# A change to a kernel

A Trainium2 kernel in raw Bass. Each change is traced through the code before it is run; then its result is given, and at the end why.

## The inputs

From the reference program:

~~~python
kernel_name = 'mk_seq_preln_d2_jaxref_r8_9f8cfd'
~~~

The reference program's inputs, by name, type and shape:

~~~text
L0_attn_x: float32 [4, 512, 256]
L0_attn_q_kernel: float32 [16, 256, 128]
L0_attn_kv_kernel: float32 [2, 8, 256, 128]
L0_attn_out_kernel: float32 [16, 128, 256]
L0_attn_q_norm_scale: float32 [128]
L0_attn_k_norm_scale: float32 [128]
L0_ffn_gate_w: float32 [16, 256]
L0_ffn_w1: float32 [16, 352, 256]
L0_ffn_w2: float32 [16, 256, 176]
L0_ffn_shared_w1: float32 [704, 256]
L0_ffn_shared_w2: float32 [256, 352]
L1_attn_Wq: float32 [256, 256]
L1_attn_Wk: float32 [256, 256]
L1_attn_Wv: float32 [256, 256]
L1_attn_Wo: float32 [256, 256]
L1_attn_bo: float32 [256]
L1_ffn_w1: float32 [1024, 256]
L1_ffn_b1: float32 [1024]
L1_ffn_w2: float32 [256, 1024]
L1_ffn_b2: float32 [256]
~~~

## The kernel

This version passes the check below. Parts that the changes do not touch are left out, as marked.

~~~python
from contextlib import ExitStack
import concourse.bass as bass
from concourse import mybir
F32 = mybir.dt.float32
F32R = mybir.dt.float32r
BF16 = mybir.dt.bfloat16
ALU = mybir.AluOpType
ACT = mybir.ActivationFunctionType
AX = mybir.AxisListType
P = 128
BATCHES, SEQ, D = 4, 512, 256
TT = SEQ // P
KT = D // P
NTILES = BATCHES * TT
LN_EPS = 1e-5
HEADS0, KV0, HD0 = 16, 8, 128
RMS_EPS = 1e-6
ATTN_SCALE0 = 0.08838834764831845
GROUPS = KV0
STEPS = GROUPS * TT
RAW_RING, QK_RING, PROB_RING = 9, 4, 3
LAST_LAG = 8
EXPERTS, INTER, TOP_K, SHARED = 16, 176, 6, 352
FEATS = EXPERTS * INTER + SHARED
FT = -(-FEATS // P)
PIECE = 32
HEADS1, HD1 = 16, 16
PAIRS = HEADS1 // 2
C_CHUNKS = PAIRS // 2 + 1
C_CHUNK = 2 * 2 * KT * P
VW = 32
MAX_ROW = 48
SCALE1 = 0.25
DFF = 1024
HT = DFF // P
H_RING = 3
ROUTE, ROUTED = 22, 16
SG_RING = 3
QUANT_EPS = 1e-8
def build(nc, dram, out):
    with ExitStack() as ctx:
        def sem(name):
            return ctx.enter_context(nc.semaphore(name))
        def sb(name, shape, dt=F32, where=None):
            return (where or ctx).enter_context(nc.sbuf_tensor(name, shape, dt))
        ps = ctx.enter_context(nc.psum_tensor("ps", [P, 8, 512], F32))
        x_res = sb("x_res", [P, NTILES, D])
# ... lines 48 to 56 left out
        ident = sb("ident", [P, P])
# ... lines 58 to 120 left out
        bo1 = sb("bo1", [P, D], where=part_c)
# ... lines 122 to 133 left out
        oT1 = sb("oT1", [P, 2, SEQ], where=part_c)
        oinv = sb("oinv", [P, 2, TT, 4], where=part_c)
        otok = sb("otok", [P, TT, D], where=part_c)
        oTn = sb("oTn", [P, KT, SEQ], where=part_c)
# ... lines 138 to 199 left out
        m_turned, qsm_ready = sem("m_turned"), sem("qsm_ready")
        st_ready, p1_ready = sem("st_ready"), sem("p1_ready")
        o1_ready, oT1_kept, o1_turned = sem("o1_ready"), sem("oT1_kept"), sem("o1_turned")
        o1_inv, o1_normed = sem("o1_inv"), sem("o1_normed")
        on_turned, oTn_ready, out1_ready = sem("on_turned"), sem("oTn_ready"), sem("out1_ready")
        out1_summed, out1_added = sem("out1_summed"), sem("out1_added")
        quant_step, wabs_summed, quantized = sem("quant_step"), sem("wabs_summed"), sem("quantized")
        h_ready, h_act, h_high, h_split, h_used = (
            sem("h_ready"), sem("h_act"), sem("h_high"), sem("h_split"), sem("h_used"))
        block = ctx.enter_context(nc.Block())
        def wait(eng, s, value):
            if not (isinstance(value, int) and value <= 0):
                eng.wait_ge(s, value)
        HEADS_AT = {34: (0, 1), 35: (2,), 36: (3, 4), 37: (5,), 38: (6, 7), 39: (8,)}
        OLD_HEADS_AT = {0: (9, 10), 1: (11, 12), 2: (13,), 3: (14,), 4: (15,)}
        EARLY_TURNS = 3
        OLD_STEPS = 8
        def heads_next(n, new, old):
            if n == STEPS + LAST_LAG - 1:
                return (OLD_HEADS_AT[0], 0) if new else ((), 0)
            if n + 1 in HEADS_AT:
                return (HEADS_AT[n + 1], 0) if new else ((), 0)
            return (OLD_HEADS_AT.get(n + 1, ()), -1) if old else ((), 0)
# ... lines 223 to 225 left out
        def slot_age(j):
            age = 1
            while sg_slot(j - age) != sg_slot(j):
                age += 1
            return age
        C_ORDER = (0, C_CHUNKS - 1, *range(1, C_CHUNKS - 1))
        C_SPLIT_AT = {0: C_ORDER[1:3], 1: C_ORDER[3:]}
# ... lines 233 to 236 left out
        def _(sp):
            sp.dma_start(ident[:], dram["c_ident"]).then_inc(consts_loaded, 16)
            sp.dma_start(x_res[:, 0:TT, :], dram["x"][0].rearrange("(t p) d -> p t d", p=P)).then_inc(x_loaded, 16)
            for i in range(GROUPS):
                sp.dma_start(wqkv_in[:, i], dram["wqkv"][:, i]).then_inc(wqkv_loaded[i], 16)
# ... lines 242 to 263 left out
            for name, dst in (("wo1", wo1), ("c_vones", vones)):
                sp.dma_start(dst[:], dram[name]).then_inc(c_rest_loaded, 16)
            sp.dma_start(bo1[:], dram["bo1"].unsqueeze(0).to_broadcast((P, D))).then_inc(c_rest_loaded, 16)
            for name, dst in (("wm1", wm1), ("wm2", wm2), ("b1m", b1m), ("b2m", b2m)):
                sp.dma_start(dst[:], dram[name]).then_inc(wd_loaded, 16)
            for b in range(BATCHES):
                sp.wait_ge(y_added, (BATCHES + b + 1) * TT)
                sp.dma_start(out[b].rearrange("(t p) d -> p t d", p=P),
                             x_res[:, b * TT:(b + 1) * TT, :]).then_inc(out_stored, 16)
            sp.wait_ge(out_stored, 16 * BATCHES)
        @block.gpsimd
        def _(pool):
# ... lines 276 to 280 left out
            def rstd(i):
                pool.wait_ge(ln_var, i + 1)
                nc.gpsimd.tensor_tensor(ln_rs[:], ln_ve[:], minus_half[:, 0:TT], ALU.pow).then_inc(ln_rstd, 1)
            rstd(0)
            def attention_step(b, n, new, old):
                heads, back = heads_next(n, new, old)
                def split_weights(h):
                    pool.wait_ge(wo0_high, (b + back) * HEADS0 + h + 1)
                    nc.gpsimd.tensor_tensor(wo_parts[1][:, h % 2, :], wo0[:, h, :], wo_parts[0][:, h % 2, :],
                                            ALU.subtract).then_inc(wo0_split, 1)
# ... lines 291 to 294 left out
                if new and n < STEPS:
                    k, s = b * STEPS + n, n % 2
                    pool.wait_ge(summed, k + 1)
                    if n >= 2:
                        pool.wait_ge(qk_normed, k - 1)
                    nc.gpsimd.tensor_tensor(msq[:, s, :], ssum[:, s, :], eps_sum[:], ALU.add).then_inc(meaned, 1)
                    pool.wait_ge(meaned, k + 1)
                    nc.gpsimd.tensor_tensor(rms[:, s, :], msq[:, s, :], minus_half[:, 0:3],
                                            ALU.pow).then_inc(rms_ready, 1)
                    pool.wait_ge(roped, k + 1)
                    nc.gpsimd.tensor_tensor(rope1[:, s, :], rope1[:, s, :], rope2[:, s, :],
                                            ALU.add).then_inc(rotated, 1)
                for h in heads[1:2]:
                    split_weights(h)
# ... lines 309 to 320 left out
        def _(dve):
            V = nc.vector
            def x_tile(b, t):
                return x_res[:, bass.ds(b * TT + t, 1), :].rearrange("p a d -> p (a d)")
            def norm_stats(i, b):
                for t in range(TT):
                    V.bn_stats(bn_st[:, t, :], x_tile(b, t)).then_inc(ln_stats, 1)
                dve.wait_ge(ln_stats, i * TT + TT)
                V.memset(spare[:, 0:1], 0.0)
                for t in range(TT):
                    V.bn_aggr(bn_mv[:, t, :], bn_st[:, t, :]).then_inc(ln_aggr, 1)
                dve.wait_ge(ln_aggr, i * TT + TT)
                V.tensor_scalar(ln_ve[:], bn_mv[:, :, 1], LN_EPS, None, ALU.add).then_inc(ln_var, 1)
            def norm_apply(i, b):
                dve.wait_ge(ln_rstd, i + 1)
                dve.wait_ge(xn_turned, i * KT + 1)
                for t in range(TT):
                    V.tensor_scalar(xn[:, t, :], x_tile(b, t), bn_mv[:, t, 0:1], ln_rs[:, t:t + 1],
                                    ALU.subtract, ALU.mult).then_inc(xn_ready, 1)
            def split_xnT(i):
                for c in range(KT):
                    dve.wait_ge(xnT_high, i * KT + c + 1)
                    V.tensor_tensor(xnT[1][:, c, :], ps[:, c, :], xnT[0][:, c, :], ALU.subtract
                                    ).then_inc(xnT_ready, 1)
# ... lines 345 to 349 left out
            def split_wqkv(g):
                dve.wait_ge(wqkv_high, g + 1)
                V.tensor_tensor(*(w[:, g].rearrange("p c f -> p (c f)") for w in (wqkv[1], wqkv_in, wqkv[0])),
                                ALU.subtract).then_inc(wqkv_split, 1)
# ... lines 354 to 367 left out
            def attention_step(b, n, new, old):
                heads, back = heads_next(n, new, old)
                def split_head(h):
                    dve.wait_ge(enc_high, (b + back) * HEADS0 + h + 1)
                    V.tensor_tensor(enc_parts[1][h % 2][:], encT[:, h, :], enc_parts[0][h % 2][:],
                                    ALU.subtract).then_inc(enc_split, 1)
# ... lines 374 to 427 left out
                if old and n in (6, 7):
                    half = n - 6
                    dve.wait_ge(out0_ready, b * 2 - 1 + half)
                    for t in (2 * half, 2 * half + 1):
                        V.tensor_tensor(x_tile(b - 1, t), ps[:, 6 + half, (t % 2) * D:(t % 2 + 1) * D],
                                        x_tile(b - 1, t), ALU.add).then_inc(out0_added, 1)
                    if n == 7:
                        dve.wait_ge(out0_added, b * TT)
# ... lines 436 to 454 left out
                def link(ins, wait_now=True):
                    links[0] += 1
                    ins.then_inc(route_step, 1)
                    if wait_now:
                        dve.wait_ge(route_step, b * ROUTE + (4 + links[0]))
# ... lines 460 to 488 left out
            def add_half(b, half):
                dve.wait_ge(y_turned, b * 2 + half + 1)
                for t in (2 * half, 2 * half + 1):
                    V.tensor_tensor(x_tile(b, t), ps[:, 7, (t % 2) * D:(t % 2 + 1) * D], x_tile(b, t),
                                    ALU.add).then_inc(y_added, 1)
            def expert_step(b, j, new, old):
                if new and isinstance(b, int) and j + 2 < FT:
# ... lines 496 to 500 left out
                def gated():
                    dve.wait_ge(silu_ready, b * FT + j + 1)
                    s = sg_slot(j)
                    V.tensor_tensor(sg[:, s, :], ps[:, 2 + j % 2, :], sg[:, s, :], ALU.mult).then_inc(gated_ready, 1)
# ... lines 505 to 507 left out
                if m is not None and (new if m >= 0 else old):
# ... lines 509 to 517 left out
                    V.tensor_tensor(moe_act[1][:, m % FT % 2, :], sg[:, s, :], moe_act[0][:, m % FT % 2, :],
                                    ALU.subtract).then_inc(act_ready, 1)
                elif old and j == 2:
                    add_half(b - 1, 0)
                if new and j == 0:
# ... lines 523 to 529 left out
            def split_moe(j):
                dve.wait_ge(moe_high, j + 1)
                V.tensor_tensor(w1moe[1][:, j], w1_in[:, j % 2], w1moe[0][:, j], ALU.subtract)
                V.tensor_tensor(w2moe[1][:, j, :], w2_in[:, j % 2, :], w2moe[0][:, j, :], ALU.subtract
                                ).then_inc(moe_split, 1)
# ... lines 535 to 548 left out
            def split_chunk(q):
                dve.wait_ge(wc_high, C_ORDER.index(q) + 1)
                V.tensor_tensor(wc[1][:, q, :], wc_in[:, q, :], wc[0][:, q, :], ALU.subtract).then_inc(wc_split, 1)
            split_chunk(C_ORDER[0])
            def pair_step(b, n, new, old):
                kb, kq, i_next = b * PAIRS, b * (PAIRS // 2), b + 2 * BATCHES + 1
                valid = lambda m: new if m >= 0 else old
                for i in range(2 * TT):
                    if valid(n - 1):
                        m = n - 1
                        h, t = i // TT, i % TT
                        dve.wait_ge(s1_ready, (kb + m) * 2 * TT + i + 1)
                        col = 64 * h + MAX_ROW
                        V.tensor_reduce(nm1[:, m % 2, t, col:col + 1], ps[:, 2 + i % 2, :], AX.X, ALU.max,
                                        negate=True).then_inc(s1_max, 1)
                    if i == 0 and valid(n - 2):
                        m = n - 2
                        k = kb + m
                        dve.wait_ge(m_turned, k + 1)
                        if old or m >= 2:
                            dve.wait_ge(st_ready, (k - 1) * 2 * TT)
                        V.tensor_tensor(qsm[:, m % 2, :], ps[:, 7, :], qst[:, m % 2, :], ALU.add
                                        ).then_inc(qsm_ready, 1)
                    if i == 5 and new:
                        k = kb + n
                        dve.wait_ge(qk1_hi, 2 * (k + 1))
                        if old or n >= 2:
                            dve.wait_ge(qsm_ready, k - 1)
                        V.scalar_tensor_tensor(qst[:, n % 2, :], qhi[:, n % 2, :], stack[:, 0:1], ps[:, 0, :],
                                               ALU.mult, ALU.add).then_inc(qk1_stacked, 1)
                        if old or n >= 4:
                            dve.wait_ge(st_ready, (k - 3) * 2 * TT)
                        V.scalar_tensor_tensor(kst[:, n % 4, :], khi[:, n % 2, :], stack[:, 1:2], ps[:, 1, :],
                                               ALU.mult, ALU.add).then_inc(qk1_stacked, 1)
                    if i == 5 and n % 2 == 1 and valid((n - 5) // 2):
                        u = (n - 5) // 2
                        c0 = (u % (PAIRS // 2)) * 4 * HD1
                        if u == 0 and old:
                            dve.wait_ge(on_turned, KT * b)
                        dve.wait_ge(o1_turned, kq + u + 1)
                        o4 = ps[:, 6, :].rearrange("p (t h c) -> p t h c", t=TT, h=4)
                        V.reciprocal(oinv[:, u % 2, :, :], o4[:, :, :, HD1]).then_inc(o1_inv, 1)
                        dve.wait_ge(o1_inv, kq + u + 1)
                        V.tensor_tensor(otok[:, :, c0:c0 + 4 * HD1].rearrange("p t (h c) -> p t h c", h=4),
                                        o4[:, :, :, 0:HD1], oinv[:, u % 2, :, :].unsqueeze(3).to_broadcast((P, TT, 4, HD1)),
                                        ALU.mult).then_inc(o1_normed, 1)
                if new and n in (2, 3):
                    for t in (2 * n - 4, 2 * n - 3):
                        dve.wait_ge(v_ready, b * TT + t + 1)
                        V.tensor_tensor(v1[:, t, :], ps[:, t % 2, :], vones[:], ALU.add).then_inc(v_kept, 1)
                if new and n == 4:
                    norm_stats(i_next, (b + 1) % BATCHES)
                if new and n == 6:
                    norm_apply(i_next, (b + 1) % BATCHES)
                if old and n == 5:
                    for half in range(2):
                        xs = x_res[:, bass.ds((b - 1) * TT + 2 * half, 2), :]
                        dve.wait_ge(out1_ready, 2 * b - 1 + half)
                        V.tensor_tensor(xs, ps[:, 7 - half, :].rearrange("p (t d) -> p t d", t=2), xs, ALU.add
                                        ).then_inc(out1_summed, 1)
                        dve.wait_ge(out1_summed, 2 * b - 1 + half)
                        V.tensor_tensor(xs, xs, bo1[:].unsqueeze(1).to_broadcast((P, 2, D)), ALU.add
                                        ).then_inc(out1_added, 1)
                if new and n == PAIRS - 1:
                    split_xnT(i_next)
            flat = [w[:].rearrange("p a f -> p (a f)") for w in (wm1, wm2)]
            tern = [w[:].rearrange("p a f -> p (a f)") for w in (wt1, wt2)]
            def ternary_scales():
                dve.wait_ge(wabs_summed, 1)
                V.tensor_scalar(wscl[:], ps[:, 0, 0:2], 1.0 / (DFF * D), QUANT_EPS, ALU.mult, ALU.max
                                ).then_inc(quant_step, 1)
                dve.wait_ge(quant_step, 4)
                V.tensor_scalar(whalf[:], wscl[:], 0.5, None, ALU.mult).then_inc(quant_step, 1)
                V.tensor_scalar(wmhalf[:], wscl[:], -0.5, None, ALU.mult).then_inc(quant_step, 1)
                dve.wait_ge(quant_step, 6)
            def ternary_weights(i):
                V.tensor_scalar(wneg[:, i, :], flat[i], wmhalf[:, i:i + 1], None, ALU.is_lt).then_inc(quant_step, 1)
                dve.wait_ge(quant_step, 7 + i)
                V.scalar_tensor_tensor(tern[i], flat[i], whalf[:, i:i + 1], wneg[:, i, :], ALU.is_gt, ALU.subtract
                                       ).then_inc(quantized, 1)
            V.memset(ones[:], 1.0).then_inc(quant_step, 1)
            for n in range(PAIRS):
                if n == 0:
                    dve.wait_ge(c_rest_loaded, 4 * 16)
                pair_step(0, n, True, False)
                for q in C_SPLIT_AT.get(n, ()):
                    split_chunk(q)
                if n >= PAIRS - 2:
                    i = n - (PAIRS - 2)
                    dve.wait_ge(wd_loaded, 4 * 16)
                    V.tensor_reduce(wabs[:, i:i + 1], flat[i], AX.X, ALU.add, apply_absolute_value=True
                                    ).then_inc(quant_step, 1)
            with dve.Fori(1, BATCHES) as b:
                for n in range(PAIRS):
                    pair_step(b, n, True, True)
            for n in range(6):
                pair_step(BATCHES, n, False, True)
                if n == 0:
                    ternary_scales()
                if n < 4 and n >= 2:
                    ternary_weights(n - 2)
            dve.wait_ge(out1_added, 2 * BATCHES)
            def mlp_step(b, f, new, old, following):
                i_next = b + 3 * BATCHES + 1
                if following and f == 2:
                    norm_stats(i_next, b + 1)
                if following and f == 4:
                    norm_apply(i_next, b + 1)
                m = hidden_split(f)
                if m is not None and (new if m >= 0 else old):
                    k, s = b * HT + m, m % HT % H_RING
                    dve.wait_ge(h_high, k + 1)
                    V.tensor_tensor(hact2[1][:, s, :], hact[:, s, :], hact2[0][:, s, :], ALU.subtract
                                    ).then_inc(h_split, 1)
                if following and f == HT:
                    split_xnT(i_next)
                if old and f in (2, 3):
                    half, i = f - 2, b + BATCHES - 1
                    dve.wait_ge(y_turned, i * 2 + half + 1)
                    for t in (2 * half, 2 * half + 1):
                        V.tensor_tensor(x_tile(b - 1, t), ps[:, 4 + half, (t % 2) * D:(t % 2 + 1) * D],
                                        x_tile(b - 1, t), ALU.add).then_inc(y_added, 1)
            for f in range(HT + 1):
                mlp_step(0, f, True, False, True)
# ... lines 673 to 680 left out
        def _(act):
            A = nc.scalar.activation
            def keep_xnT(i):
                for c in range(KT):
                    act.wait_ge(xn_turned, i * KT + c + 2)
                    A(xnT[0][:, c, :], ps[:, c, :], ACT.Copy).then_inc(xnT_high, 1)
            keep_xnT(0)
            def split_wqkv(g):
                act.wait_ge(wqkv_loaded[g], 16)
                A(*(w[:, g].rearrange("p c f -> p (c f)") for w in (wqkv[0], wqkv_in)), ACT.Copy
                  ).then_inc(wqkv_high, 1)
            split_wqkv(0)
            def attention_step(b, n, new, old):
                k0 = b * STEPS
                heads, back = heads_next(n, new, old)
                def split_head(h):
                    act.wait_ge(enc_ready, (b + back) * STEPS + (h // 2 + 1) * TT)
                    if h >= 2:
                        act.wait_ge(head_used, (b + back) * HEADS0 + h - 1)
                    A(enc_parts[0][h % 2][:], encT[:, h, :], ACT.Copy).then_inc(enc_high, 1)
                    A(wo_parts[0][:, h % 2, :], wo0[:, h, :], ACT.Copy).then_inc(wo0_high, 1)
                if new and 7 <= n < STEPS + 7:
                    m = n - 7
# ... lines 704 to 707 left out
                    kt = slice(1, 4, 2) if m % TT == 0 else slice(0, 4)
                    A(probT[:, s, kt, :], ps[:, 5, :].rearrange("p (a f) -> p a f", a=4)[:, kt, :], ACT.Copy
                      ).then_inc(probT_ready, 1)
                if new and n == STEPS + 1:
# ... lines 712 to 714 left out
                if new and n < STEPS:
                    k, s = k0 + n, n % 2
                    act.wait_ge(projected, k + 1)
                    A(raw[:, n % RAW_RING, :], ps[:, s, :], ACT.Copy).then_inc(raw_kept, 1)
                    if n >= 2:
                        act.wait_ge(rotated, k - 1)
                    A(sq[:, s, :], ps[:, s, 0:3 * P], ACT.Square).then_inc(squared, 1)
                if new and n >= 8:
# ... lines 723 to 725 left out
                    A(encT[:, 2 * g:2 * g + 2, t * P:(t + 1) * P],
                      ps[:, 6, 0:2 * P].rearrange("p (h f) -> p h f", h=2), ACT.Copy).then_inc(enc_ready, 1)
                if new and 4 <= n < STEPS + 4:
                    m = n - 4
# ... lines 730 to 739 left out
                if new and 2 <= n < STEPS + 2:
                    m = n - 2
                    act.wait_ge(qk_turned, k0 + m + 1)
                    A(qkT[:, m % QK_RING, :, :], ps[:, 5 if m < EARLY_TURNS else 2, 0:3 * P].rearrange("p (h f) -> p h f", h=3), ACT.Copy
                      ).then_inc(qkT_ready, 1)
                for h in heads[1:2]:
                    split_head(h)
                if old and n == 4:
                    act.wait_ge(out0_summed, b)
                    A(yT[:, 0, :], ps[:, 2, :], ACT.Copy).then_inc(out0_kept, 1)
                    act.wait_ge(head_used, b * HEADS0)
                    A(yT[:, 1, :], ps[:, 7, :], ACT.Copy).then_inc(out0_kept, 1)
            for n in range(STEPS + LAST_LAG):
                if n == LAST_LAG:
# ... lines 754 to 764 left out
            def split_moe(j):
                act.wait_ge(moe_loaded[j % 2], 32 * (j // 2 + 1))
                A(w1moe[0][:, j], w1_in[:, j % 2], ACT.Copy)
                A(w2moe[0][:, j, :], w2_in[:, j % 2, :], ACT.Copy).then_inc(moe_high, 1)
            def expert_step(b, j, new, old):
                if new and isinstance(b, int) and j + 2 < FT:
# ... lines 771 to 774 left out
                if m is not None and (new if m >= 0 else old):
# ... lines 776 to 778 left out
                    if old or m >= 2:
                        act.wait_ge(y_used, k - age + 1)
                    A(moe_act[0][:, m % FT % 2, :], sg[:, sg_slot(m), :], ACT.Copy).then_inc(act_high, 1)
                if new and j == FT:
                    keep_xnT(b + BATCHES + 1)
# ... lines 784 to 788 left out
                if old and j == 1:
                    act.wait_ge(y_used, b * FT)
                    for c in range(KT):
                        A(yT[:, c, :], ps[:, 4 + c, :], ACT.Copy).then_inc(yT_ready, 1)
            def silu(b, j, old):
                k, age = b * FT + j, slot_age(j)
                act.wait_ge(gu_ready, k + 1)
                if old or j >= age:
                    act.wait_ge(act_ready, k - age + 1)
                A(sg[:, sg_slot(j), :], ps[:, j % 2, :], ACT.Silu).then_inc(silu_ready, 1)
            act.wait_ge(wb_loaded, 16)
            A(gate[0][:], gate_in, ACT.Copy).then_inc(gate_high, 1)
            split_moe(0)
            split_moe(1)
# ... lines 803 to 809 left out
            def split_chunk(q):
                act.wait_ge(wc_loaded[q], 16)
                A(wc[0][:, q, :], wc_in[:, q, :], ACT.Copy).then_inc(wc_high, 1)
            split_chunk(C_ORDER[0])
            def pair_step(b, n, new, old):
                kb, kq = b * PAIRS, b * (PAIRS // 2)
                valid = lambda m: new if m >= 0 else old
                for i in range(2 * TT):
                    if valid(n - 2):
                        m = n - 2
                        h, c, u = i // TT, i % TT, m // 2
                        if i == 0 and (old or m >= 4):
                            act.wait_ge(o1_ready, kq + u - 1)
                        act.wait_ge(st_ready, (kb + m) * 2 * TT + i + 1)
                        A(pT1[:, u % 2, 2 * (m % 2) + h, c, :], ps[:, 4 + i % 2, :], ACT.Exp, scale=SCALE1
                          ).then_inc(p1_ready, 1)
                    if new and i == 3:
                        k = kb + n
                        act.wait_ge(qk1_ready, k + 1)
                        if old or n >= 2:
                            act.wait_ge(qk1_stacked, 2 * (k - 1))
                        A(qhi[:, n % 2, :], ps[:, 0, :], ACT.Copy).then_inc(qk1_hi, 1)
                        A(khi[:, n % 2, :], ps[:, 1, :], ACT.Identity, bias=stack[:, 2:3]).then_inc(qk1_hi, 1)
                    if old and n == 4 and i in (1, 7):
                        c = i // 7
                        act.wait_ge(on_turned, KT * b - 1 + c)
                        A(oTn[:, c, :], ps[:, 6 + c, :], ACT.Copy).then_inc(oTn_ready, 1)
                if n % 2 == 0 and valid((n - 4) // 2):
                    u = (n - 4) // 2
                    act.wait_ge(o1_ready, kq + u + 1)
                    if old or u >= 2:
                        act.wait_ge(o1_turned, kq + u - 1)
                    A(oT1[:, u % 2, :], ps[:, 6, :], ACT.Copy).then_inc(oT1_kept, 1)
                if new and n == PAIRS - 1:
                    keep_xnT(b + 2 * BATCHES + 1)
            act.wait_ge(c_rest_loaded, 4 * 16)
            for n in range(PAIRS):
                if n == 4:
                    act.wait_ge(wc_split, C_CHUNKS)
                pair_step(0, n, True, False)
                for q in C_SPLIT_AT.get(n, ()):
                    split_chunk(q)
            with act.Fori(1, BATCHES) as b:
                for n in range(PAIRS):
                    pair_step(b, n, True, True)
            for n in range(5):
                pair_step(BATCHES, n, False, True)
            act.wait_ge(wd_loaded, 4 * 16)
            def mlp_step(b, f, new, old, following):
                if new and f < HT:
                    k, s, age = b * HT + f, f % H_RING, hidden_age(f)
                    act.wait_ge(h_ready, k + 1)
                    if old or f >= age:
                        act.wait_ge(h_split, k - age + 1)
                    A(hact[:, s, :], ps[:, 2 + f % 2, :], ACT.Gelu, bias=b1m[:, f:f + 1]).then_inc(h_act, 1)
                    act.wait_ge(h_act, k + 1)
                    if old or f >= age:
                        act.wait_ge(h_used, k - age + 1)
                    A(hact2[0][:, s, :], hact[:, s, :], ACT.Copy).then_inc(h_high, 1)
                if following and f == HT:
                    keep_xnT(b + 3 * BATCHES + 1)
                if old and f == 0:
                    act.wait_ge(h_used, b * HT)
                    for c in range(KT):
                        A(yT[:, c, :], ps[:, 6 + c, :], ACT.Identity, bias=b2m[:, c:c + 1]).then_inc(yT_ready, 1)
# ... lines 875 to 883 left out
        def _(pe):
            MM, T = nc.tensor.matmul, nc.tensor.transpose
            def split_product(out, left, right, first, last):
                MM(out, left[0], right[1], start=first, stop=False)
                MM(out, left[1], right[0], start=False, stop=False)
                return MM(out, left[0], right[0], start=False, stop=last)
            def turn_xn(i):
                pe.wait_ge(xn_ready, i * TT + TT)
                for c in range(KT):
                    for t in range(TT):
                        ins = T(ps[:, c, t * P:(t + 1) * P], xn[:, t, c * P:(c + 1) * P], ident[:])
                    ins.then_inc(xn_turned, 1)
            pe.wait_ge(consts_loaded, 16)
            pe.wait_ge(masks_loaded, 32)
            turn_xn(0)
            def attention_step(b, n, new, old):
# ... lines 900 to 919 left out
                if new and n >= 8:
# ... lines 921 to 923 left out
                    if m >= 1:
                        pe.wait_ge(enc_ready, k)
                    elif old:
                        pe.wait_ge(out0_added, b * TT - 2)
                    parts = (1,) if t == 0 else (0, 1)
                    for part in parts:
                        ins = MM(ps[:, 6, 0:2 * P], raw[:, (m - 1 + part) % RAW_RING, 3 * P:4 * P],
                                 probT[:, s, part::2, :], start=part == parts[0], stop=part == 1)
                    ins.then_inc(attended, 1)
# ... lines 933 to 1008 left out
            def turn_half(b, half):
                for t in (2 * half, 2 * half + 1):
                    for c in range(KT):
                        ins = T(ps[:, 7, (t % 2) * D + c * P:(t % 2) * D + (c + 1) * P],
                                yT[:, c, t * P:(t + 1) * P], ident[:])
                ins.then_inc(y_turned, 1)
            def expert_step(b, j, new, old):
                k = b * FT + j
                def combine(m):
                    if old or m >= 1:
                        pe.wait_ge(weighted, b * FT + m)
                    MM(ps[:, 6, :], sel[:, m % FT, :], cpieces[:], start=True, stop=True).then_inc(c_ready, 1)
                def down(m):
                    pe.wait_ge(act_ready, b * FT + m + 1)
                    if old and m == 0:
                        pe.wait_ge(yT_ready, b * KT)
                    for c in range(KT):
                        ins = split_product(ps[:, 4 + c, :], [w[:, m % FT, c * P:(c + 1) * P] for w in w2moe],
                                            [a[:, m % FT % 2, :] for a in moe_act], m % FT == 0, m % FT == FT - 1)
                    ins.then_inc(y_used, 1)
# ... lines 1029 to 1054 left out
                if new and j == 1:
                    pe.wait_ge(route_step, b * ROUTE + (4 + ROUTED))
                    for t in range(TT):
                        ins = T(ps[0:PIECE, 7, t * P:(t + 1) * P], comb[:, t, :], ident[:])
                    ins.then_inc(comb_turned, 1)
                if new and j == 2:
# ... lines 1061 to 1085 left out
            def pair_step(b, n, new, old):
                kb, kq = b * PAIRS, b * (PAIRS // 2)
                valid = lambda m: new if m >= 0 else old
                if new and n == 0:
                    pe.wait_ge(xnT_ready, (b + 2 * BATCHES) * KT + KT)
                if not old and n % 2 == 0:
                    pe.wait_ge(wc_split, C_ORDER.index(n // 2) + 1)
                for i in range(2 * TT + 2):
                    if valid(n - 1) and i < 2 * TT:
                        m = n - 1
                        k = kb + m
                        h, t = i // TT, i % TT
                        rows = slice(64 * h, 64 * h + 64)
                        if i == 0:
                            pe.wait_ge(qk1_stacked, 2 * (k + 1))
                        if old or m >= 1 or i >= 2:
                            pe.wait_ge(s1_max, k * 2 * TT + i - 1)
                        MM(ps[:, 2 + i % 2, :], qst[rows, m % 2, t * P:(t + 1) * P], kst[rows, m % 4, :],
                           start=True, stop=True).then_inc(s1_ready, 1)
                    if old and n == 4 and i in (0, 5):
                        c = i // 5
                        pe.wait_ge(o1_normed, kq)
                        if c == 1 and new:
                            pe.wait_ge(qsm_ready, kb + 3)
                        for t in range(TT):
                            ins = T(ps[:, 6 + c, t * P:(t + 1) * P], otok[:, t, c * P:(c + 1) * P], ident[:])
                        ins.then_inc(on_turned, 1)
                    if i == 0 and valid(n - 2):
                        m = n - 2
                        k = kb + m
                        pe.wait_ge(s1_max, (k + 1) * 2 * TT)
                        if old or m >= 1:
                            pe.wait_ge(qsm_ready, k)
                        if old and n == 5:
                            pe.wait_ge(oTn_ready, KT * b)
                        if old and n == 6:
                            pe.wait_ge(out1_summed, 2 * b - 1)
                        for t in range(TT):
                            ins = T(ps[:, 7, t * P:(t + 1) * P], nm1[:, m % 2, t, :], ident[:])
                        ins.then_inc(m_turned, 1)
                    if new and i < 2 * KT:
                        k = kb + n
                        if i == 0:
                            if old or n >= 1:
                                pe.wait_ge(qk1_stacked, 2 * k)
                            if n in (3, 4):
                                pe.wait_ge(v_kept, b * TT + 2 * n - 4)
                        bank, c = i // KT, i % KT
                        ins = split_product(ps[:, bank, :], [w[:, n, bank, c, :] for w in wqk1],
                                            [x[:, c, :] for x in xnT], c == 0, c == KT - 1)
                        if i == 2 * KT - 1:
                            ins.then_inc(qk1_ready, 1)
                    if valid(n - 2) and i >= 2:
                        m, e = n - 2, i - 2
                        k = kb + m
                        h, t = e // TT, e % TT
                        rows = slice(64 * h, 64 * h + 64)
                        if e == 0:
                            pe.wait_ge(qsm_ready, k + 1)
                        if old or m >= 1 or e >= 2:
                            pe.wait_ge(p1_ready, k * 2 * TT + e - 1)
                        MM(ps[:, 4 + e % 2, :], kst[rows, m % 4, t * P:(t + 1) * P], qsm[rows, m % 2, :],
                           start=True, stop=True).then_inc(st_ready, 1)
                    if n % 2 == 0 and valid((n - 4) // 2) and 4 <= i < 4 + TT:
                        u, c = (n - 4) // 2, i - 4
                        if c == 0:
                            pe.wait_ge(p1_ready, (kb + 2 * u + 2) * 2 * TT)
                            if old or u >= 1:
                                pe.wait_ge(o1_normed, kq + u)
                            if old and n == 4:
                                pe.wait_ge(oTn_ready, KT * b - 1)
                            if old and n == 6:
                                pe.wait_ge(out1_summed, 2 * b)
                        for h in range(4):
                            col = (4 * (u % (PAIRS // 2)) + h) * VW
                            ins = MM(ps[VW * h:VW * (h + 1), 6, :], v1[:, c, col:col + VW],
                                     pT1[:, u % 2, h, c, :], start=c == 0, stop=c == TT - 1,
                                     tile_position=(0, VW * h), skip_group_check=True)
                        if c == TT - 1:
                            ins.then_inc(o1_ready, 1)
                    if n % 2 == 1 and valid((n - 5) // 2) and i == 3:
                        u = (n - 5) // 2
                        pe.wait_ge(oT1_kept, kq + u + 1)
                        for t in range(TT):
                            ins = T(ps[:, 6, t * P:(t + 1) * P], oT1[:, u % 2, t * P:(t + 1) * P], ident[:])
                        ins.then_inc(o1_turned, 1)
                    if old and n == 5 and i in (5, 8):
                        half = i // 8
                        pe.wait_ge(oTn_ready, KT * b)
                        if new:
                            if half == 0:
                                pe.wait_ge(qsm_ready, kb + 4)
                            else:
                                pe.wait_ge(o1_normed, kq + 1)
                        for t in (2 * half, 2 * half + 1):
                            for c in range(KT):
                                ins = MM(ps[:, 7 - half, (t % 2) * D:(t % 2 + 1) * D],
                                         oTn[:, c, t * P:(t + 1) * P], wo1[:, c, :], start=c == 0, stop=c == KT - 1)
                        ins.then_inc(out1_ready, 1)
                if new and n in (2, 3):
                    pe.wait_ge(qk1_stacked, 2 * (kb + n + 1))
                    if n == 2:
                        pe.wait_ge(c_rest_loaded, 4 * 16)
                        pe.wait_ge(wc_split, C_CHUNKS)
                    for t in (2 * n - 4, 2 * n - 3):
                        for c in range(KT):
                            ins = split_product(ps[:, t % 2, :], [x[:, c, t * P:(t + 1) * P] for x in xnT],
                                                [w[:, c, :] for w in wv1], c == 0, c == KT - 1)
                        ins.then_inc(v_ready, 1)
                if new and n == PAIRS - 1:
                    pe.wait_ge(qk1_stacked, 2 * (kb + PAIRS))
                    turn_xn(b + 2 * BATCHES + 1)
            for n in range(PAIRS):
                pair_step(0, n, True, False)
            with pe.Fori(1, BATCHES) as b:
                for n in range(PAIRS):
                    pair_step(b, n, True, True)
            pe.wait_ge(quant_step, 3)
            pe.wait_ge(xnT_ready, 3 * BATCHES * KT + KT)
            MM(ps[:, 0, 0:2], ones[:], wabs[:], start=True, stop=True).then_inc(wabs_summed, 1)
            for n in range(6):
                pair_step(BATCHES, n, False, True)
            pe.wait_ge(out1_added, 2 * BATCHES)
            def mlp_step(b, f, new, old, following):
                def down(m):
                    pe.wait_ge(h_split, b * HT + m + 1)
                    if old and m == 0:
                        pe.wait_ge(yT_ready, (b + BATCHES) * KT)
                    for c in range(KT):
                        for part in (1, 0):
                            ins = MM(ps[:, 6 + c, :], wt2[:, m % HT, c * P:(c + 1) * P],
                                     hact2[part][:, m % HT % H_RING, :], start=m % HT == 0 and part == 1,
                                     stop=m % HT == HT - 1 and part == 0)
                    ins.then_inc(h_used, 1)
                m = hidden_used(f)
                if following and f == HT:
                    turn_xn(b + 3 * BATCHES + 1)
                if f in (0, HT) and (new if m >= 0 else old):
                    down(m)
                if new and f < HT:
                    k = b * HT + f
                    if f == 0:
                        pe.wait_ge(xnT_ready, (b + 3 * BATCHES) * KT + KT)
                    if old or f >= 2:
                        pe.wait_ge(h_act, k - 1)
                    for c in range(KT):
                        for part in (1, 0):
                            ins = MM(ps[:, 2 + f % 2, :], wt1[:, c, f * P:(f + 1) * P], xnT[part][:, c, :],
                                     start=c == 0 and part == 1, stop=c == KT - 1 and part == 0)
                    ins.then_inc(h_ready, 1)
                if new and m is not None and 0 < f < HT:
                    down(m)
                if old and f in (2, 3):
                    half, i = f - 2, b + BATCHES - 1
                    pe.wait_ge(yT_ready, i * KT + KT)
                    for t in (2 * half, 2 * half + 1):
                        for c in range(KT):
                            ins = T(ps[:, 4 + half, (t % 2) * D + c * P:(t % 2) * D + (c + 1) * P],
                                    yT[:, c, t * P:(t + 1) * P], ident[:])
                    ins.then_inc(y_turned, 1)
            pe.wait_ge(quantized, 2)
# ... lines 1247 to 1255 left out
def kernel(**inputs):
# ... lines 1257 to 1259 left out
    def tiles(a, k):
        return np.ascontiguousarray(a.reshape(k, P, -1).transpose(1, 0, 2))
# ... lines 1262 to 1274 left out
    for half in range(2):
# ... lines 1276 to 1283 left out
    for src in (g["L1_attn_Wq"], g["L1_attn_Wk"]):
        w = np.zeros((D, HEADS1, 4, HD1), np.float32)
        w[:, :, 0:3, :] = src.reshape(D, HEADS1, 1, HD1)
        qk.append(tiles(w.reshape(D, -1), KT).reshape(P, KT, PAIRS, P).transpose(0, 2, 1, 3))
    w = np.zeros((D, HEADS1, VW), np.float32)
    w[:, :, 0:HD1] = g["L1_attn_Wv"].reshape(D, HEADS1, HD1)
    arrays["wc"] = np.concatenate([np.stack(qk, 2).reshape(P, C_CHUNKS - 1, C_CHUNK),
                                   tiles(w.reshape(D, -1), KT).reshape(P, 1, C_CHUNK)], 1)
    arrays["wo1"] = tiles(g["L1_attn_Wo"], KT)
    arrays["bo1"] = g["L1_attn_bo"]
    arrays["wm1"] = tiles(g["L1_ffn_w1"].T, KT)
    arrays["wm2"] = tiles(g["L1_ffn_w2"].T, HT)
# ... lines 1296 to 1321 left out
    for name, a in arrays.items():
        a = np.ascontiguousarray(a)
        feeds[f"in_{name}"] = a
        dram[name] = nc.dram_tensor(f"in_{name}", a.shape, mybir.dt.from_np(a.dtype), kind="ExternalInput").ap()
    out = nc.dram_tensor("out_x", (BATCHES, SEQ, D), F32, kind="ExternalOutput").ap()
# ... lines 1327 to 1330 left out
~~~

## The check

Each version is built for the chip and then run in the instruction-level simulator with its race detector on. The run must end, and the outputs must be finite and agree with the reference within bounds. A version can fail by a data race, a semaphore race, a deadlock, NaN or inf, wrong values, a read of memory that it has not written, or a refusal by the build. The simulator fills memory that was never written with NaN and refuses most reads of bytes that still belong to an earlier tile.

## Change 1, to the kernel above

~~~diff
--- before.py
+++ after.py
@@ -580,18 +580,27 @@
                             dve.wait_ge(st_ready, (k - 3) * 2 * TT)
                         V.scalar_tensor_tensor(kst[:, n % 4, :], khi[:, n % 2, :], stack[:, 1:2], ps[:, 1, :],
                                                ALU.mult, ALU.add).then_inc(qk1_stacked, 1)
-                    if i == 5 and n % 2 == 1 and valid((n - 5) // 2):
-                        u = (n - 5) // 2
+                    if i == 5 and n % 2 == 0 and valid((n - 6) // 2):
+                        u = (n - 6) // 2
                         c0 = (u % (PAIRS // 2)) * 4 * HD1
                         if u == 0 and old:
                             dve.wait_ge(on_turned, KT * b)
                         dve.wait_ge(o1_turned, kq + u + 1)
-                        o4 = ps[:, 6, :].rearrange("p (t h c) -> p t h c", t=TT, h=4)
+                        o4 = ps[:, 7, :].rearrange("p (t h c) -> p t h c", t=TT, h=4)
                         V.reciprocal(oinv[:, u % 2, :, :], o4[:, :, :, HD1]).then_inc(o1_inv, 1)
                         dve.wait_ge(o1_inv, kq + u + 1)
                         V.tensor_tensor(otok[:, :, c0:c0 + 4 * HD1].rearrange("p t (h c) -> p t h c", h=4),
                                         o4[:, :, :, 0:HD1], oinv[:, u % 2, :, :].unsqueeze(3).to_broadcast((P, TT, 4, HD1)),
                                         ALU.mult).then_inc(o1_normed, 1)
+                    if old and n == 7 and i in (4, 7):
+                        half = i // 7
+                        xs = x_res[:, bass.ds((b - 1) * TT + 2 * half, 2), :]
+                        dve.wait_ge(out1_ready, 2 * b - 1 + half)
+                        V.tensor_tensor(xs, ps[:, 7, :].rearrange("p (t d) -> p t d", t=2), xs, ALU.add
+                                        ).then_inc(out1_summed, 1)
+                        dve.wait_ge(out1_summed, 2 * b - 1 + half)
+                        V.tensor_tensor(xs, xs, bo1[:].unsqueeze(1).to_broadcast((P, 2, D)), ALU.add
+                                        ).then_inc(out1_added, 1)
                 if new and n in (2, 3):
                     for t in (2 * n - 4, 2 * n - 3):
                         dve.wait_ge(v_ready, b * TT + t + 1)
@@ -600,15 +609,6 @@
                     norm_stats(i_next, (b + 1) % BATCHES)
                 if new and n == 6:
                     norm_apply(i_next, (b + 1) % BATCHES)
-                if old and n == 5:
-                    for half in range(2):
-                        xs = x_res[:, bass.ds((b - 1) * TT + 2 * half, 2), :]
-                        dve.wait_ge(out1_ready, 2 * b - 1 + half)
-                        V.tensor_tensor(xs, ps[:, 7 - half, :].rearrange("p (t d) -> p t d", t=2), xs, ALU.add
-                                        ).then_inc(out1_summed, 1)
-                        dve.wait_ge(out1_summed, 2 * b - 1 + half)
-                        V.tensor_tensor(xs, xs, bo1[:].unsqueeze(1).to_broadcast((P, 2, D)), ALU.add
-                                        ).then_inc(out1_added, 1)
                 if new and n == PAIRS - 1:
                     split_xnT(i_next)
             flat = [w[:].rearrange("p a f -> p (a f)") for w in (wm1, wm2)]
@@ -641,7 +641,7 @@
             with dve.Fori(1, BATCHES) as b:
                 for n in range(PAIRS):
                     pair_step(b, n, True, True)
-            for n in range(6):
+            for n in range(PAIRS):
                 pair_step(BATCHES, n, False, True)
                 if n == 0:
                     ternary_scales()
@@ -823,19 +823,19 @@
                         act.wait_ge(st_ready, (kb + m) * 2 * TT + i + 1)
                         A(pT1[:, u % 2, 2 * (m % 2) + h, c, :], ps[:, 4 + i % 2, :], ACT.Exp, scale=SCALE1
                           ).then_inc(p1_ready, 1)
-                    if new and i == 3:
+                    if new and i == 2:
                         k = kb + n
                         act.wait_ge(qk1_ready, k + 1)
                         if old or n >= 2:
                             act.wait_ge(qk1_stacked, 2 * (k - 1))
                         A(qhi[:, n % 2, :], ps[:, 0, :], ACT.Copy).then_inc(qk1_hi, 1)
                         A(khi[:, n % 2, :], ps[:, 1, :], ACT.Identity, bias=stack[:, 2:3]).then_inc(qk1_hi, 1)
-                    if old and n == 4 and i in (1, 7):
-                        c = i // 7
+                    if old and n == 5 and i in (3, 6):
+                        c = i // 6
                         act.wait_ge(on_turned, KT * b - 1 + c)
-                        A(oTn[:, c, :], ps[:, 6 + c, :], ACT.Copy).then_inc(oTn_ready, 1)
-                if n % 2 == 0 and valid((n - 4) // 2):
-                    u = (n - 4) // 2
+                        A(oTn[:, c, :], ps[:, 7, :], ACT.Copy).then_inc(oTn_ready, 1)
+                if n % 2 == 1 and valid((n - 5) // 2):
+                    u = (n - 5) // 2
                     act.wait_ge(o1_ready, kq + u + 1)
                     if old or u >= 2:
                         act.wait_ge(o1_turned, kq + u - 1)
@@ -852,9 +852,10 @@
             with act.Fori(1, BATCHES) as b:
                 for n in range(PAIRS):
                     pair_step(b, n, True, True)
-            for n in range(5):
+            for n in range(6):
                 pair_step(BATCHES, n, False, True)
             act.wait_ge(wd_loaded, 4 * 16)
+            act.wait_ge(out1_added, 2 * BATCHES)
             def mlp_step(b, f, new, old, following):
                 if new and f < HT:
                     k, s, age = b * HT + f, f % H_RING, hidden_age(f)
@@ -1102,13 +1103,15 @@
                             pe.wait_ge(s1_max, k * 2 * TT + i - 1)
                         MM(ps[:, 2 + i % 2, :], qst[rows, m % 2, t * P:(t + 1) * P], kst[rows, m % 4, :],
                            start=True, stop=True).then_inc(s1_ready, 1)
-                    if old and n == 4 and i in (0, 5):
-                        c = i // 5
+                    if old and n == 5 and i in (3, 7):
+                        c = i // 7
                         pe.wait_ge(o1_normed, kq)
-                        if c == 1 and new:
-                            pe.wait_ge(qsm_ready, kb + 3)
+                        if new:
+                            pe.wait_ge(qsm_ready, kb + n - 1)
+                        if c == 1:
+                            pe.wait_ge(oTn_ready, KT * b - 1)
                         for t in range(TT):
-                            ins = T(ps[:, 6 + c, t * P:(t + 1) * P], otok[:, t, c * P:(c + 1) * P], ident[:])
+                            ins = T(ps[:, 7, t * P:(t + 1) * P], otok[:, t, c * P:(c + 1) * P], ident[:])
                         ins.then_inc(on_turned, 1)
                     if i == 0 and valid(n - 2):
                         m = n - 2
@@ -1116,10 +1119,10 @@
                         pe.wait_ge(s1_max, (k + 1) * 2 * TT)
                         if old or m >= 1:
                             pe.wait_ge(qsm_ready, k)
-                        if old and n == 5:
+                        if n % 2 == 1 and valid((n - 7) // 2):
+                            pe.wait_ge(o1_normed, kq + (n - 7) // 2 + 1)
+                        if old and n == 6:
                             pe.wait_ge(oTn_ready, KT * b)
-                        if old and n == 6:
-                            pe.wait_ge(out1_summed, 2 * b - 1)
                         for t in range(TT):
                             ins = T(ps[:, 7, t * P:(t + 1) * P], nm1[:, m % 2, t, :], ident[:])
                         ins.then_inc(m_turned, 1)
@@ -1146,16 +1149,12 @@
                             pe.wait_ge(p1_ready, k * 2 * TT + e - 1)
                         MM(ps[:, 4 + e % 2, :], kst[rows, m % 4, t * P:(t + 1) * P], qsm[rows, m % 2, :],
                            start=True, stop=True).then_inc(st_ready, 1)
-                    if n % 2 == 0 and valid((n - 4) // 2) and 4 <= i < 4 + TT:
-                        u, c = (n - 4) // 2, i - 4
+                    if valid(n // 2 - 2) and i in (5, 7):
+                        u, c = n // 2 - 2, n % 2 * 2 + i // 7
                         if c == 0:
                             pe.wait_ge(p1_ready, (kb + 2 * u + 2) * 2 * TT)
                             if old or u >= 1:
-                                pe.wait_ge(o1_normed, kq + u)
-                            if old and n == 4:
-                                pe.wait_ge(oTn_ready, KT * b - 1)
-                            if old and n == 6:
-                                pe.wait_ge(out1_summed, 2 * b)
+                                pe.wait_ge(oT1_kept, kq + u)
                         for h in range(4):
                             col = (4 * (u % (PAIRS // 2)) + h) * VW
                             ins = MM(ps[VW * h:VW * (h + 1), 6, :], v1[:, c, col:col + VW],
@@ -1163,23 +1162,26 @@
                                      tile_position=(0, VW * h), skip_group_check=True)
                         if c == TT - 1:
                             ins.then_inc(o1_ready, 1)
-                    if n % 2 == 1 and valid((n - 5) // 2) and i == 3:
-                        u = (n - 5) // 2
+                    if n % 2 == 0 and valid((n - 6) // 2) and i == 3:
+                        u = (n - 6) // 2
                         pe.wait_ge(oT1_kept, kq + u + 1)
+                        if valid(n - 2):
+                            pe.wait_ge(qsm_ready, kb + n - 1)
+                        else:
+                            pe.wait_ge(o1_normed, kq + u)
                         for t in range(TT):
-                            ins = T(ps[:, 6, t * P:(t + 1) * P], oT1[:, u % 2, t * P:(t + 1) * P], ident[:])
+                            ins = T(ps[:, 7, t * P:(t + 1) * P], oT1[:, u % 2, t * P:(t + 1) * P], ident[:])
                         ins.then_inc(o1_turned, 1)
-                    if old and n == 5 and i in (5, 8):
-                        half = i // 8
+                    if old and n == 7 and i in (3, 6):
+                        half = i // 6
                         pe.wait_ge(oTn_ready, KT * b)
-                        if new:
-                            if half == 0:
-                                pe.wait_ge(qsm_ready, kb + 4)
-                            else:
-                                pe.wait_ge(o1_normed, kq + 1)
+                        if half == 1:
+                            pe.wait_ge(out1_summed, 2 * b - 1)
+                        elif new:
+                            pe.wait_ge(qsm_ready, kb + n - 1)
                         for t in (2 * half, 2 * half + 1):
                             for c in range(KT):
-                                ins = MM(ps[:, 7 - half, (t % 2) * D:(t % 2 + 1) * D],
+                                ins = MM(ps[:, 7, (t % 2) * D:(t % 2 + 1) * D],
                                          oTn[:, c, t * P:(t + 1) * P], wo1[:, c, :], start=c == 0, stop=c == KT - 1)
                         ins.then_inc(out1_ready, 1)
                 if new and n in (2, 3):
@@ -1195,6 +1197,8 @@
                 if new and n == PAIRS - 1:
                     pe.wait_ge(qk1_stacked, 2 * (kb + PAIRS))
                     turn_xn(b + 2 * BATCHES + 1)
+                if old and n == PAIRS - 1:
+                    pe.wait_ge(out1_summed, 2 * b)
             for n in range(PAIRS):
                 pair_step(0, n, True, False)
             with pe.Fori(1, BATCHES) as b:
@@ -1203,9 +1207,8 @@
             pe.wait_ge(quant_step, 3)
             pe.wait_ge(xnT_ready, 3 * BATCHES * KT + KT)
             MM(ps[:, 0, 0:2], ones[:], wabs[:], start=True, stop=True).then_inc(wabs_summed, 1)
-            for n in range(6):
+            for n in range(PAIRS):
                 pair_step(BATCHES, n, False, True)
-            pe.wait_ge(out1_added, 2 * BATCHES)
             def mlp_step(b, f, new, old, following):
                 def down(m):
                     pe.wait_ge(h_split, b * HT + m + 1)
~~~

### Trace

1. Hunks in order.
- DVE `pair_step`: o1 normalisation moves from odd to even n, `u = (n - 6) // 2`, and reads bank 7 instead of 6. The out1 additions move from after step 5 to n == 7, i 4 and 7, both on bank 7; the old block goes.
- DVE tail: `range(6)` becomes `range(PAIRS)`.
- ACT: qhi/khi at i == 2. oTn copies at n == 5, i 3 and 6, from bank 7. oT1 copy at odd n, `u = (n - 5) // 2`, from bank 6. The tail grows to 6 steps, then waits for `out1_added`.
- PE: otok transposes at n == 5, i 3 and 7, bank 7. New waits before the nm1 transpose. o1 products spread over two steps at i 5 and 7, bank 6. oT1 transpose at even n, i == 3, bank 7. out1 at n == 7, i 3 and 6, bank 7. A wait for `out1_summed` ends step 7. The tail grows to 8 steps, and the `out1_added` wait goes.

2. Do the o1 chunks cover all four c? `u, c = n // 2 - 2, n % 2 * 2 + i // 7`. At n=4, u=0, i=5 gives c=0 and i=7 gives c=1; at n=5, c=2 and 3. For old work, n=0,1 gives u=-2 and n=2,3 gives u=-1. Each group starts at c=0 and stops at c=3. Bank 6 receives nothing else in between, so no other start clears its bits. The group n=6,7 closes before the `Fori` boundary.

3. v1 lifetime: is old v1 overwritten before u=-1 is finished? At n=2 PE reads c=0,1, then issues v products for t=0,1. DVE rewrites v1[:,0:2] only after `v_ready`. At n=3 PE reads old c=2,3 at i 5 and 7, then issues t=2,3. The Trainium skill's TensorE page says matmuls complete in program order, so `v_ready` covers the reads. For u=0 at n=4, `pe.wait_ge(v_kept, b * TT + 2 * n - 4)` gives 4b+4 before c=0. Both sides are ordered.

4. pT1 slots. ACT at m even, n=m+2, waits `o1_ready >= kq + u - 1`. For m=0 of b=1 this is kq-1=3, met by u=-2 at PE n=1, i=7. For m=2, n=4, it is kq=4, met by n=3, i=7. The u=-1 slot is therefore free. PE c=0 waits p1_ready (kb+2u+2)*8; for u=0 that covers m=0,1, made by ACT at n=2,3. Neither wait looks forward.

5. Bank 6. c=0 waits `oT1_kept >= kq + u`. With u=1 at n=6 this is kq+1, raised by ACT at the end of n=5. u=-2 at n=0 needs kq-2, raised at ACT n=7 of the previous batch. ACT reads only after `o1_ready >= kq+u+1`, from PE at i=7. oT1 slots wait `o1_turned >= kq+u-1`: for u=2 at n=9, that is n=1 of the next trip, it needs u=0, turned at n=6. There is no conflict in the bank.

6. Bank 7 in a middle trip, b=1, kb=8, kq=4. Who overwrites an unread result?
- n=0, i=0: nm1 for m=-2, after `qsm_ready >= 6`, the m=-3 read. i=3: oT1 of u=-3, after qsm_ready 7. DVE normalises at i=5, raising o1_normed to 2.
- n=1, i=0: waits o1_normed `4 + (-3) + 1` = 2, exactly that value.
- n=2, i=3: u=-2 after qsm_ready 9. n=3 waits 3. n=4: u=-1. n=5, i=0 waits 4.
- n=5, i=3: otok c=0 after qsm_ready 12, which is m=3 of this step. i=7: c=1 after oTn_ready 1.
- n=6, i=0: waits oTn_ready 2. i=3: u=0 after qsm_ready 13. n=7, i=0 waits o1_normed 5.
- n=7, i=3: out1 half 0 after qsm_ready 14; i=6: half 1 after out1_summed 1; the step ends on out1_summed 2, before the next nm1 transpose.
Every hand-over has a wait on its reader.

7. First trip, b=0: odd steps 1, 3, 5 have no valid `(n - 7) // 2`. n=6, i=3 waits oT1_kept 1 and qsm_ready 5. n=7, i=0 waits o1_normed 1. No old block runs. The skipped wait for u=0 leaves the first o1 product at n=4, as before, so its distance from the preceding phase does not shrink.

8. Last trip, b=4, kq=16, new False. n=0, i=3 has valid(-2), so qsm_ready 31. n=2 takes the else branch, o1_normed 14, while m=-1's qsm was already awaited by the n=1 score product at e == 0. n=4 waits 15. n=5 waits 16, then transposes otok. ACT's six steps reach its n=5 copies. n=7 waits oTn_ready 8 and out1_summed 7, then 8. DVE's eight steps raise those. At n=6, u=0 is invalid on both PE and DVE, so their counts agree.

9. Deadlock at n=5? ACT i=3 needs st_ready 4, from PE i=5, and on_turned 2b-1, from PE i=3. PE i=7 needs oTn_ready 2b-1 from ACT i=3. ACT i=6 needs PE i=7 and st_ready 7 from PE i=8, which needs p1_ready 5, from ACT i=4. It advances. The moved qhi copy at ACT i=2 needs PE i=4 for its Exp and qk1_ready from PE i=3; DVE i=5 uses it.

10. Deadlock at n=7? DVE i=4 takes s1_ready 5, after PE has issued half 0 at i=3. PE i=6 half 1 needs DVE i=4's sum. DVE i=7 then takes half 1. PE's step-end wait follows `turn_xn`, and DVE's additions precede `split_xnT`, so no cycle forms. At n=6, DVE i=5 needs o1_turned from PE i=3, which needs ACT's end of n=5, which needs PE n=5, i=7. This is acyclic.

11. SBUF reuse. otok: DVE u=0 at n=6 waits `on_turned >= KT*b`, so both transposes have read it. oTn is rewritten at the next n=5 after on_turned, behind PE's n=7 reads in completion order. x_res of batch b-1 is summed at n=7, while `norm_stats` reads (b+1)%4; at b=3 this is batch 0, written in b=1. The bias addition waits out1_summed 2b-1+half.

12. The removed PE wait for `out1_added`. MLP bank 7 follows out1_summed 8; bank 6 follows oT1_kept at n=4; banks 2 and 3 follow s1_max at n=1. hact may reuse part_c bytes such as bo1, but ACT now waits `out1_added` itself and DVE already does. PE writes no SBUF.

13. `ternary_weights(1)` at DVE n=3 formerly followed o1_turned kq; now PE may still read v1 and pT1 then. Would wt2 or wneg share those bytes? Their allocations are left out. `ternary_weights(0)` at n=2 already ran without such a wait, which tells nothing about wt2. This stays an open risk.

14. Operands: DVE and ACT read PSUM, each with one PSUM tensor input, and out1's halves of 512 fp32 fill one bank. Nothing new is illegal.

15. No printed line yields a failure. The riskiest access is the shared bank 7 across out1 half 1 and the next trip's nm1 transpose, closed by `pe.wait_ge(out1_summed, 2 * b)`. What remains is the unseen allocation of step 13. The forecast is a pass.

Verdict before the run: it passes the check (chance of passing: 85 in 100).

### Result

The version passed the check.

## Why change 1 passed

A near version failed with a data race:

~~~text
RaceCondition: Single-core race (core 0)
WRITE(hact_hi) without proper synchronization with prior op READ(bo1) which is DVE instruction #2359, but this WRITE is only synchronized with DVE instructions through #2358.
Prior Instruction I-3955 : DVE TensorTensor wait:S[out1_summed]>=8 out=[dt.float32@x_res_set+3584:[[4096, 128], [1, 512]]] in=[dt.float32@x_res_set+3584:[[4096, 128], [1, 512]], dt.float32@bo1_set:[[256, 128], [0, 2], [1, 256]]] op=AluOpType.add  update:S[out1_added]++1
[cut]
~~~

From that version to this one:

~~~diff
--- before.py
+++ after.py
@@ -856,4 +856,5 @@
                 pair_step(BATCHES, n, False, True)
             act.wait_ge(wd_loaded, 4 * 16)
+            act.wait_ge(out1_added, 2 * BATCHES)
             def mlp_step(b, f, new, old, following):
                 if new and f < HT:
~~~

The weakest place is the start of the MLP phase. The change deletes `pe.wait_ge(out1_added, 2 * BATCHES)` from PE. In the kernel before it, that wait stood ahead of the first MLP matmul, so ACT inherited it through `h_ready`. Now PE ends its last step with `pe.wait_ge(out1_summed, 2 * b)`, which for b=4 is 8 and covers the PSUM read but not the bias addition that follows.

The near version lacks ACT's own wait. The message names the consequence: a write of `hact_hi` (likely `hact2[0]`, whose declaration is left out) against DVE #2359, which reads `bo1` and raises `out1_added`. The write was ordered only through #2358, likely the final `out1_summed` addition. The deciding rule comes from the code and the message: a write into reused bytes must be synchronized through their last reader, not only through an instruction before it; here the reader itself raises the signal, `out1_added`. `act.wait_ge(out1_added, 2 * BATCHES)` waits for all 8 such additions before any MLP activation.

The bank 7 hand-overs also hold. `qsm_ready`, `oTn_ready`, `o1_normed` and `out1_summed` each wait on the reader before the next TensorE write, down to out1_summed 2 at the end of trip b=1.

On a chip. No chip run of this version is shown, and a pass in the simulator leaves that open.

The trace in hindsight. The forecast was right. Step 12 decided it: it saw the removed PE wait, the reuse of `bo1` and ACT's own wait. Its "may reuse part_c bytes such as bo1" rested on left-out allocations; the message confirms an overlap of `hact_hi` with `bo1`. Step 6's bank 7 counts recompute correctly. Step 13's doubt over the bytes of `wt2` and `wneg` rested on left-out lines. The pass settles it for the simulator's race detector only.

To carry over. When a change removes or weakens a wait at a phase boundary, list every engine that inherited it through another semaphore, and check that each first writer of reused SBUF bytes still waits for their last reader, not for an earlier instruction of that reader's chain.
